# A change to a kernel

A Trainium2 kernel in raw Bass. Each change is traced through the code before it is run; then its result is given, and at the end why.

## The inputs

The reference program's inputs, by name, type and shape:

~~~text
x: float32 [64, 64, 256]
ctx_2048: float32 [64, 64, 256]
L0_attn_Wq: float32 [256, 2048]
L0_attn_Wk: float32 [256, 512]
L0_attn_Wv: float32 [256, 512]
L0_attn_Wo: float32 [2048, 256]
L0_xattn_wq: float32 [256, 2048]
L0_xattn_wk: float32 [256, 512]
L0_xattn_wv: float32 [256, 512]
L0_xattn_wo: float32 [2048, 256]
L0_xattn_wk_ctx: float32 [256, 512]
L0_xattn_wv_ctx: float32 [256, 512]
L0_xattn_q_norm_w: float32 [128]
L0_xattn_k_norm_w: float32 [128]
L0_ffn_w_gate: float32 [1024, 256]
L0_ffn_w_up: float32 [1024, 256]
L0_ffn_w_down: float32 [256, 1024]
L1_attn_q_weight: float32 [256, 256]
L1_attn_k_weight: float32 [256, 256]
L1_attn_v_weight: float32 [256, 256]
L1_attn_o_weight: float32 [256, 256]
L1_attn_q_bias: float32 [256]
L1_attn_k_bias: float32 [256]
L1_attn_v_bias: float32 [256]
L1_attn_o_bias: float32 [256]
L1_xattn_Wq: float32 [256, 256]
L1_xattn_Wk: float32 [64, 256]
L1_xattn_Wv: float32 [64, 256]
L1_xattn_Wfc: float32 [256, 256]
L1_xattn_bfc: float32 [256]
L1_ffn_input2: float32 [256, 256]
L1_ffn_scale: float32 []
L1_ffn_scale1: float32 []
~~~

## The kernel

This version passes the check below. Parts that the changes do not touch are left out, as marked.

~~~python
import concourse.bass as bass
from concourse import mybir
from contextlib import ExitStack
F32 = mybir.dt.float32
F32R = mybir.dt.float32r
BF16 = mybir.dt.bfloat16
FP8 = mybir.dt.float8e4
ALU = mybir.AluOpType
ACT = mybir.ActivationFunctionType
AX = mybir.AxisListType
D = 256
C = D // 128
S = 64
# ... lines 14 to 16 left out
RMS_EPS = 1e-6
def nth(turn, per_turn, k, unit=1):
    return turn * (per_turn * unit) + (k * unit + 1)
def hold(engine, passed):
    engine.sem_inc(passed, 1)
def product(pe, out, left, right, start, stop):
    pe.matmul(out, left[0], right[0], start=start, stop=False)
    pe.matmul(out, left[0], right[1], start=False, stop=False)
    return pe.matmul(out, left[1], right[0], start=False, stop=stop)
def parts(split):
    return split(0), split(1)
# ... lines 28 to 31 left out
def split_high(act, piece, high_ready):
    high, low, full = piece
    act.copy(high, full).then_inc(high_ready, 1)
# ... lines 35 to 44 left out
class Shared:
    def __init__(self, nc, ctx, t, turns):
        self.nc, self.t, self.turns = nc, t, turns
        self.x = ctx.enter_context(nc.sbuf_tensor("sh_x", [128, NT, D], F32))
        self.bank = [ctx.enter_context(nc.psum_tensor(f"bank{b}", [128, 512], F32)) for b in range(8)]
        self.ident = ctx.enter_context(nc.sbuf_tensor("sh_ident", [128, 128], F32))
        self.minus_half = ctx.enter_context(nc.sbuf_tensor("sh_minus_half", [128, 8], F32))
        self.passed_dve = nc.alloc_semaphore("sh_passed_dve")
# ... lines 53 to 57 left out
        self.shift = ctx.enter_context(nc.sbuf_tensor("sh_shift", [128, 2], F32))
# ... lines 59 to 87 left out
def self_attention_block(nc, sh):
    t = sh.t
    H, G, HD = 16, 4, 128
    R = H // G
    T2 = 256
    NB = T2 // S
    SCALE = float(HD) ** -0.5
    with ExitStack() as ctx:
        def sb(name, shape, dt=F32):
            return ctx.enter_context(nc.sbuf_tensor("a_" + name, shape, dt))
        def sem(name):
            s = nc.alloc_semaphore("a_" + name)
            looped.append(s)
            return s
# ... lines 102 to 108 left out
        xT = sb("xT", [128, 2, C, T2], F32R)
        kT = sb("kT", [128, G, T2])
        v = sb("v", [128, 2, G * HD])
        qT = sb("qT", [128, G, NB, R, S])
        probs = sb("probs", [128, 2, 512])
        mx = sb("mx", [128, 2, 8])
        sums = sb("sums", [128, 2, 8])
        rs = sb("rs", [128, 2, 8])
        pT = sb("pT", [128, 2, 2, 2, 2 * R // 2, S])
        with nc.sbuf_tensor("a_stage", [128, 2, C * H * HD], F32) as stage:
# ... lines 119 to 125 left out
        bA, bS, bP, bO, bY = sh.bank[0:2], sh.bank[2], sh.bank[3], sh.bank[4:6], sh.bank[6:8]
        pieces = to_split(wk, folded_k, 1) + to_split(wq, folded_q, C) + to_split(wv, full_v, 1) + to_split(wo, full_o, 1)
        w_loaded = [nc.alloc_semaphore(f"a_w_loaded{n}") for n in range(4)]
        tables_loaded = nc.alloc_semaphore("a_tables_loaded")
        w_folded = nc.alloc_semaphore("a_w_folded")
        w_high = nc.alloc_semaphore("a_w_high")
# ... lines 132 to 143 left out
        scores_used = sem("scores_used")
        exp_ready = sem("exp_ready")
        sum_ready = sem("sum_ready")
# ... lines 147 to 149 left out
        pT_taken = sem("pT_taken")
# ... lines 151 to 272 left out
        def _(dve):
# ... lines 274 to 303 left out
            def maximum(i, g):
                dve.wait_ge(scores_ready, nth(i, G, g + 1))
                sc = bS[:, :].rearrange("p (a k) -> p a k", k=S)
                dve.tensor_reduce(mx[:, g % 2, :], sc, AX.X, ALU.max).then_inc(max_ready, 1)
                dve.wait_ge(max_ready, nth(i, G, g + 1))
                dve.tensor_tensor(probs[:, g % 2, :].rearrange("p (a k) -> p a k", k=S), sc,
                                  mx[:, g % 2, :].unsqueeze(2).to_broadcast([128, 8, S]), ALU.subtract).then_inc(scores_used, 1)
            def total(i, g):
                dve.wait_ge(exp_ready, nth(i, G, g + 1))
                dve.tensor_reduce(sums[:, g % 2, :], probs[:, g % 2, :].rearrange("p (a k) -> p a k", k=S),
                                  AX.X, ALU.add).then_inc(sum_ready, 1)
                dve.wait_ge(sum_ready, nth(i, G, g + 1))
                dve.reciprocal(rs[:, g % 2, :], sums[:, g % 2, :]).then_inc(rs_ready, 1)
            def low_o(i, g):
                heads = slice(g * R, (g + 1) * R)
                for r in range(2):
                    rows = slice(r * 128, (r + 1) * 128)
                    dve.wait_ge(o_taken, nth(i, 2 * G, 2 * g + r + 1))
                    dve.tensor_tensor(oT[:, 1, heads, rows].rearrange("p h (b q) -> p b h q", b=2),
                                      bO[r][:, :].rearrange("p (b h q) -> p b h q", b=2, h=R),
                                      oT[:, 0, heads, rows].bitcast(F32).rearrange("p h (b q) -> p b h q", b=2), ALU.subtract).then_inc(o_low, 1)
            def turn(now, before):
# ... lines 326 to 343 left out
                if before is not None:
                    low_o(before, G - 1)
                    residual_stats(dve, sh, before, 2, [b[:, 0:D] for b in bY], y_ready, res_ready, stats_ready, meanvar_ready, norm_done)
# ... lines 347 to 351 left out
        def _(act):
            for n, piece in enumerate(pieces[:-1]):
                if n <= C:
                    act.wait_ge(w_folded, 2 * C + 2 * n)
                else:
                    act.wait_ge(w_loaded[2], 16)
                split_high(act, piece, w_high)
            def high_x(i):
                act.wait_ge(xT_loaded, nth(i, 1, 1, 16))
                act.wait_ge(proj_ready, nth(i, 12, 0))
                act.copy(xT[:, 0], xT_in[:, :, :]).then_inc(x_high, 1)
            def take_v(i, r):
                act.wait_ge(proj_ready, nth(i, 12, 10 + r + 1))
                act.wait_ge(o_ready, nth(i, 2 * G, 0))
                act.copy(v[:, r, :], bA[r][:, :]).then_inc(proj_act, 1)
            def exponent(i, g):
                act.wait_ge(scores_used, nth(i, G, g + 1))
                act.activation(probs[:, g % 2, :], probs[:, g % 2, :], ACT.Exp, scale=SCALE).then_inc(exp_ready, 1)
            def take_pT(i, g):
                act.wait_ge(pT_ready, nth(i, G, g + 1))
                for b in range(2):
                    keys = slice(b * S, (b + 1) * S)
                    last = act.copy(pT[keys, g % 2, :, b, :, :].rearrange("p r h q -> p r (h q)"),
                                    bP[keys, :].rearrange("p (r n) -> p r n", r=2))
                last.then_inc(pT_taken, 1)
            def take_o(i, g):
                for r in range(2):
                    act.wait_ge(o_ready, nth(i, 2 * G, 2 * g + r + 1))
                    act.copy(oT[:, 0, g * R:(g + 1) * R, r * 128:(r + 1) * 128].rearrange("p h (b q) -> p b h q", b=2),
                             bO[r][:, :].rearrange("p (b h q) -> p b h q", b=2, h=R)).then_inc(o_taken, 1)
# ... lines 382 to 402 left out
        def _(pool):
            pool.memset(sh.minus_half[:, :], -0.5).then_inc(zeroed, 1)
            pool.memset(pT[:, :, :, :, :, :].rearrange("p a b c d e -> p (a b c d e)"), 0.0).then_inc(zeroed, 1)
            pool.wait_ge(zeroed, 2)
            split_on_pool(pool, pieces[-1], w_loaded[3], wo_step)
            pool.wait_ge(x_loaded, 16)
            with pool.Fori(0, n_turns) as i:
                for g in range(G):
                    pool.wait_ge(rs_ready, nth(i, G, g + 1))
                    pr = probs[:, g % 2, :].rearrange("p (a k) -> p a k", k=S)
                    pool.tensor_tensor(pr, pr, rs[:, g % 2, :].unsqueeze(2).to_broadcast([128, 8, S]), ALU.mult).then_inc(probs_ready, 1)
                normalise(pool, sh, i, 2, meanvar_ready, norm_step, norm_done)
def cross_attention_block(nc, sh):
    t = sh.t
    H, G, HD = 16, 4, 128
    R = H // G
    HALF = HD // 2
    SCALE = 1.0 / float(HD) ** 0.5
    KC, K, Q = 0, 1, 2
    NU = 2 + G
    VC, V = NU, NU + 1
    N_PROJ = NU + 2
    with ExitStack() as ctx:
        looped = []
        def sb(name, shape, dt=F32):
            return ctx.enter_context(nc.sbuf_tensor("b_" + name, shape, dt))
        def sem(name):
            s = nc.alloc_semaphore("b_" + name)
            looped.append(s)
            return s
        wq = sb("wq", [128, 2, C, H * HD], F32R)
        wk = sb("wk", [128, 2, C, G * HD], F32R)
        wv = sb("wv", [128, 2, C, G * HD], F32R)
        wkc = sb("wkc", [128, 2, C, G * HD], F32R)
        wvc = sb("wvc", [128, 2, C, G * HD], F32R)
        wo = sb("wo", [128, 2, H, D], F32R)
# ... lines 439 to 451 stand in the diff
        rows = sb("rows", [128, NU, 512])
# ... lines 453 to 471 stand in the diff
        tables_loaded = nc.alloc_semaphore("b_tables_loaded")
        masks_ready = nc.alloc_semaphore("b_masks_ready")
        tables = nc.alloc_semaphore("b_tables")
        ctx_loaded = sem("ctx_loaded")
        ctx_high = sem("ctx_high")
        ctx_low = sem("ctx_low")
        x_low = sem("x_low")
# ... lines 479 to 501 stand in the diff
        pT_taken = sem("pT_taken")
        o_ready = sem("o_ready")
        o_taken = sem("o_taken")
        y_ready = sem("y_ready")
        res_ready, stats_ready, meanvar_ready = sem("res_ready"), sem("stats_ready"), sem("meanvar_ready")
# ... lines 507 to 512 stand in the diff
                  + to_split(wv, flat[:, C * G * HD:].rearrange("p (c n) -> p c n", c=C), 1)
                  + to_split(wq, full_q, C) + to_split(wo, full_o, 1))
        block = ctx.enter_context(nc.Block())
        @block.sync
        def _(sp):
# ... lines 518 to 520 left out
            for n, name in enumerate(("wk_ctx", "wv_ctx", "wk", "wv")):
                sp.dma_start(pieces[n][2], t["L0_xattn_" + name].rearrange("(c p) n -> p c n", p=128)).then_inc(w_loaded[n], 16)
            for n, name in enumerate(("q_norm_w", "k_norm_w")):
                sp.dma_start(norm_w[:, n, :], t["L0_xattn_" + name].rearrange("(a n) -> a n", a=1).to_broadcast([128, HD])).then_inc(tables_loaded, 16)
            sp.dma_start(cos, t["cos_rows"]).then_inc(tables_loaded, 16)
            sp.dma_start(sin, t["sin_rows"]).then_inc(tables_loaded, 16)
            sp.dma_start(probs[:, 0, :], t["causal"]).then_inc(tables_loaded, 16)
            for c in range(C):
                sp.dma_start(full_q[:, c], t["L0_xattn_wq"][c * 128:(c + 1) * 128, :]).then_inc(w_loaded[4 + c], 16)
            sp.dma_start(full_o, t["L0_xattn_wo"].rearrange("(h p) n -> p h n", p=128)).then_inc(w_loaded[4 + C], 16)
# ... lines 531 to 533 left out
        @block.tensor
        def _(pe):
            pe.wait_ge(w_ready, len(pieces) - 1)
            pe.wait_ge(masks_ready, 2)
            def turn_x(i):
# ... lines 539 to 576 stand in the diff
            def weigh_values(i, g):
                pe.wait_ge(pT_taken, nth(i, G, g + 1))
                pe.wait_ge(v_taken, nth(i, 2, 2))
                pe.wait_ge(o_low, nth(i, G, g))
                for b in range(2):
                    last = pe.matmul(bO[:, b * 256:(b + 1) * 256], v[:, b, g * HD:(g + 1) * HD],
                                     pT[:, g % 2, b].rearrange("p h q -> p (h q)"), start=True, stop=True)
                last.then_inc(o_ready, 1)
            def project_out(i, g):
# ... lines 586 to 588 left out
                for h in range(g * R, (g + 1) * R):
                    last = product(pe, bY[:, 0:D], parts(lambda a: oT[:, a, h, :]), parts(lambda a: wo[:, a, h, :]),
# ... lines 591 to 593 left out
            def turn(now, before):
                if before is not None:
                    scores(before, 0)
                if now is not None:
                    turn_x(now)
                    pe.wait_ge(ctx_low, nth(now, 1, 1))
                    project(now, KC, ctxT, wkc)
                    pe.wait_ge(x_low, nth(now, 1, 1))
                    project(now, K, xT, wk)
                    q_proj(now, 0)
                for g in range(1, G):
# ... lines 605 to 607 left out
                    if now is not None:
                        q_proj(now, g)
                    if before is not None:
                        weigh_values(before, g - 1)
                        if g >= 2:
# ... lines 613 to 633 stand in the diff
                turn(i, i - 1)
            turn(None, sh.turns - 1)
        @block.vector
        def _(dve):
            for n, piece in enumerate(pieces[:-1]):
                split_low(dve, piece, n, w_high, w_ready)
            dve.wait_ge(tables_loaded, 16 * N_TABLES)
            for n in range(2):
                dve.tensor_tensor(rope_a[:, n, :], cos, norm_w[:, n, :], ALU.mult).then_inc(tables, 1)
                for a in range(2):
                    dve.tensor_tensor(rope_b[:, n, a * HALF:(a + 1) * HALF], sin[:, a * HALF:(a + 1) * HALF],
                                      norm_w[:, n, (1 - a) * HALF:(2 - a) * HALF], ALU.mult).then_inc(tables, 1)
            dve.wait_ge(tables, 6)
            def low_ctx(i):
                dve.wait_ge(ctx_high, nth(i, 1, 1))
# ... lines 649 to 655 stand in the diff
                heads = slice(g * R, (g + 1) * R)
                dve.tensor_tensor(oT[:, 1, heads].rearrange("p h (b q) -> p b h q", b=2),
# ... lines 658 to 706 stand in the diff
                    low_ctx(now)
                if before is not None:
# ... lines 709 to 730 stand in the diff
            split_low(dve, pieces[-1], len(pieces) - 1, w_high, w_ready)
            with dve.Fori(1, sh.turns) as i:
                turn(i, i - 1)
            turn(None, sh.turns - 1)
        @block.scalar
        def _(act):
            for n, piece in enumerate(pieces[:-1]):
# ... lines 738 to 744 stand in the diff
                act.copy(x_in[:, :].rearrange("p (a n) -> p a n", a=1), sh.x[:, bass.ds(i, 1), :]).then_inc(x_in_ready, 1)
            def high_ctx(i):
                act.wait_ge(ctx_loaded, nth(i, 1, 1, 16))
                act.wait_ge(proj_ready, nth(i, N_PROJ, 0))
                act.copy(ctxT[:, 0], ctx_in[:, :, :]).then_inc(ctx_high, 1)
# ... lines 750 to 776 stand in the diff
                         bP[:, :].rearrange("p (a b n) -> p a b n", a=2, b=2)).then_inc(pT_taken, 1)
            def take_o(i, g):
                act.wait_ge(o_ready, nth(i, G, g + 1))
                act.copy(oT[:, 0, g * R:(g + 1) * R, :].rearrange("p h (b q) -> p b h q", b=2),
                         bO[:, :].rearrange("p (b h q) -> p b h q", b=2, h=R)).then_inc(o_taken, 1)
            def turn(now, before):
# ... lines 783 to 788 left out
                if now is not None:
                    square(now, KC)
                    square(now, K)
                    square(now, Q)
                for g in range(1, G):
                    if before is not None:
                        take_pT(before, g - 1)
                        exponent(before, g)
                    if now is not None:
# ... lines 798 to 811 stand in the diff
                turn(i, i - 1)
# ... lines 813 to 843 stand in the diff
            with pool.Fori(1, sh.turns) as i:
                turn(i, i - 1)
            turn(None, sh.turns - 1)
def gated_mlp_block(nc, sh):
    t = sh.t
    F = 1024
    J = F // 128
    with ExitStack() as ctx:
        looped = []
        def sb(name, shape, dt=F32):
            return ctx.enter_context(nc.sbuf_tensor("c_" + name, shape, dt))
        def sem(name):
            s = nc.alloc_semaphore("c_" + name)
            looped.append(s)
            return s
# ... lines 859 to 862 left out
        pieces = (to_split(wg, full[0][:, :].rearrange("p (c n) -> p c n", c=C), 1)
                  + to_split(wu, full[1][:, :].rearrange("p (c n) -> p c n", c=C), 1)
                  + to_split(wd, full[2][:, :].rearrange("p (j n) -> p j n", j=J), 1))
        x_in = sb("x_in", [128, 2, D])
        xT = sb("xT", [128, 2, C, 256], F32R)
# ... lines 868 to 870 left out
        bA, bT, bY = sh.bank[0:3], sh.bank[3], sh.bank[6:8]
        w_loaded = [nc.alloc_semaphore(f"c_w_loaded{n}") for n in range(3)]
        w_high = nc.alloc_semaphore("c_w_high")
# ... lines 874 to 891 left out
        def _(sp):
            for s in looped:
                sp.sem_inc(s, 1)
            for n, name in enumerate(("w_gateT", "w_upT", "w_downT")):
                sp.dma_start(pieces[n][2], t[name].rearrange("(c p) n -> p c n", p=128)).then_inc(w_loaded[n], 16)
        @block.tensor
        def _(pe):
            def turn_x(i):
                pe.wait_ge(x_in_ready, nth(i, 1, 1))
                pe.wait_ge(x_low, nth(i, 1, 0))
                for r in range(2):
                    for c in range(C):
                        last = pe.transpose(bT[:, c * 256 + r * 128:c * 256 + (r + 1) * 128],
                                            x_in[:, r, c * 128:(c + 1) * 128], sh.ident[:, :])
                last.then_inc(turned, 1)
            def gate_up(i, j):
# ... lines 908 to 910 left out
                for k, w in ((0, wg), (1, wu)):
                    for c in range(C):
                        last = product(pe, bA[j % 3][:, k * 256:(k + 1) * 256], parts(lambda a: w[:, a, c, j * 128:(j + 1) * 128]),
                                       parts(lambda a: xT[:, a, c, :]), start=(c == 0), stop=(c == C - 1))
                last.then_inc(gu_ready, 1)
            def down(i, j):
# ... lines 917 to 919 left out
                for r in range(2):
                    last = product(pe, bY[r][:, 0:D], parts(lambda a: hT[:, a, j, r * 128:(r + 1) * 128]), parts(lambda a: wd[:, a, j, :]),
# ... lines 922 to 943 left out
        def _(dve):
            def low_x(i):
                dve.wait_ge(x_high, nth(i, 1, 1))
                dve.tensor_tensor(xT[:, 1], bT[:, :].rearrange("p (c n) -> p c n", c=C), xT[:, 0].bitcast(F32), ALU.subtract).then_inc(x_low, 1)
            def gated(i, j):
                dve.wait_ge(silu_ready, nth(i, J, j + 1))
                dve.wait_ge(h_low, nth(i, J, max(j - 1, 0)))
                dve.tensor_tensor(h[:, j % 2, :], silu[:, j % 2, :], bA[j % 3][:, 256:512], ALU.mult).then_inc(h_ready, 1)
            def low_h(i, j):
                dve.wait_ge(h_high, nth(i, J, j + 1))
                dve.tensor_tensor(hT[:, 1, j, :], h[:, j % 2, :], hT[:, 0, j, :].bitcast(F32), ALU.subtract).then_inc(h_low, 1)
# ... lines 955 to 1012 left out
        self.sh, self.count = sh, count
        self.scaled, self.halved, self.squared = (sb(f"{name}_{k}", [128, 512]) for k in ("scaled", "halved", "squared"))
# ... lines 1015 to 1020 left out
        self.step = sem(name + "_step")
# ... lines 1022 to 1057 left out
def fp8_matmul_block(nc, sh):
    t = sh.t
    with ExitStack() as ctx:
        looped = []
        def sb(name, shape, dt=F32):
            return ctx.enter_context(nc.sbuf_tensor("f_" + name, shape, dt))
        def once(name):
            return nc.alloc_semaphore("f_" + name)
        def sem(name):
            s = once(name)
            looped.append(s)
            return s
# ... lines 1070 to 1073 left out
        x_in = sb("x_in", [128, 2, D])
# ... lines 1075 to 1077 left out
        bT, bY = sh.bank[0], sh.bank[6:8]
        w_loaded, scales_loaded = once("w_loaded"), once("scales_loaded")
# ... lines 1080 to 1170 left out
        if all(a is not None for a in args):
            step(*args)
    return maybe
class NarrowHeads:
    HEADS, W = 32, 8
# ... lines 1176 to 1178 left out
    SCALE = float(W) ** -0.5
    def __init__(self, nc, sh, ctx, prefix, k_split):
        self.nc, self.sh, self.k_split = nc, sh, k_split
        self.looped = []
        def sb(name, shape, dt=F32):
            return ctx.enter_context(nc.sbuf_tensor(prefix + name, shape, dt))
        def sem(name):
            s = nc.alloc_semaphore(prefix + name)
            self.looped.append(s)
            return s
        self.sb, self.sem = sb, sem
        self.bA, self.bS, self.bP, self.bO, self.bX = sh.bank[0:2], sh.bank[2:4], sh.bank[4], sh.bank[5:7], sh.bank[7]
        self.x_in = sb("x_in", [128, 2, D])
# ... lines 1192 to 1199 left out
        self.probs = sb("probs", [128, 4, 512])
        self.mx = sb("mx", [128, 2, 8])
# ... lines 1202 to 1212 left out
        self.v_taken = sem("v_taken")
# ... lines 1214 to 1216 left out
        self.scores_used = sem("scores_used")
        self.exp_ready = sem("exp_ready")
        self.pT_ready = sem("pT_ready")
        self.pT_taken = sem("pT_taken")
# ... lines 1221 to 1302 left out
    def turn_pe(self, pe, cur, back, front, after, context_ready, project_qk, project_v, project_out):
        S, PT, PV = (of_turn(lambda i, s, f=f: f(pe, i, s)) for f in (self.scores, self.turn_probs, self.weigh))
# ... lines 1305 to 1346 left out
    def softmax_start(self, dve, i, s):
        dve.wait_ge(self.scores_ready, nth(i, self.UNITS, s + 1))
        sc = self.bS[s % 2][:, :].rearrange("p (a k) -> p a k", k=S)
# ... lines 1350 to 1367 left out
    def take_q_stack(self, act, i, u):
# ... lines 1369 to 1372 left out
        src = self.bA[n % 2][:, :].rearrange("p (g r b q) -> p g r b q", g=2, r=2, b=2)
# ... lines 1374 to 1377 left out
    def take_k_stack(self, engine, i, u, heads, taken):
# ... lines 1379 to 1382 left out
        src = self.bA[n % 2][:, :].rearrange("p (g b k) -> p g b k", g=2, b=4)
        for h in heads:
            p = slice(32 * h, 32 * h + 32)
            copy = engine.copy if engine is self.nc.scalar else engine.tensor_copy
# ... lines 1387 to 1394 left out
    def take_v(self, act, i, width, repeat):
        act.wait_ge(self.v_ready, nth(i, 1, 1))
        act.wait_ge(self.o_ready, nth(i, self.UNITS, 0))
        for r in range(2):
            src = self.bX[:, r * width:(r + 1) * width]
            for b in range(2):
                rows = src[b * S:(b + 1) * S, :]
# ... lines 1402 to 1412 left out
    def take_turned(self, act, i, turned, dst, taken):
        act.wait_ge(turned, nth(i, 1, 1))
        act.copy(dst[:, :, :], self.bX[:, :].rearrange("p (c n) -> p c n", c=C)).then_inc(taken, 1)
# ... lines 1416 to 1454 left out
def grouped_cross_attention_block(nc, sh):
    t = sh.t
    with ExitStack() as ctx:
        att = NarrowHeads(nc, sh, ctx, "e_", lambda g: [(att.sel_k[:, g * 128:(g + 1) * 128], k_split[:, :])])
        sb, sem = att.sb, att.sem
# ... lines 1460 to 1463 left out
        bias = sb("bias", [128, D])
        xT = sb("xT", [128, C, 256])
# ... lines 1466 to 1472 left out
        w_loaded = nc.alloc_semaphore("e_w_loaded")
# ... lines 1474 to 1576 left out
class ChunkQuantiser:
    M = 8
    STEPS = 17
    def __init__(self, att, prefix):
        sb, sem = att.sb, att.sem
        self.passed = att.sh.passed_pool
        n = C * self.M
        self.hi, self.lo, self.bias = sb(prefix + "hi", [128, n]), sb(prefix + "lo", [128, n]), sb(prefix + "bias", [128, n])
# ... lines 1585 to 1588 left out
        self.scale, self.inv = sb(prefix + "scale", [128, n]), sb(prefix + "inv", [128, n])
        self.centred = sb(prefix + "centred", [128, C, 256])
        self.result, self.spread = sb(prefix + "result", [128, C, 256]), sb(prefix + "spread", [128, C, 256])
        self.step = sem(prefix + "step")
# ... lines 1593 to 1620 left out
    def scale_and_round(self, dve, i, powers, rounded, free):
# ... lines 1622 to 1641 left out
        for c in range(C):
            sc = self.scale[:, c * self.M:(c + 1) * self.M]
# ... lines 1644 to 1667 left out
def quantised_attention_block(nc, sh):
    t = sh.t
    with ExitStack() as ctx:
# ... lines 1671 to 1673 left out
        sb, sem = att.sb, att.sem
# ... lines 1675 to 1683 left out
        xT = sb("xT", [128, C, 256])
# ... lines 1685 to 1691 left out
        w_loaded = nc.alloc_semaphore("d_w_loaded")
# ... lines 1693 to 1765 left out
        def _(dve):
            dve.wait_ge(rows_loaded, 64)
            rows = w_rows[:, :, :, :].rearrange("p m c n -> p (m c) n")
# ... lines 1769 to 1823 left out
        def _(act):
# ... lines 1825 to 1828 left out
            def take_projections(i):
                for m, hi in ((0, att.q_hi), (1, k_hi)):
                    act.wait_ge(att.a_ready, nth(i, att.N_A, m + 1))
                    act.wait_ge(att.q_split, nth(i, 2, 0))
                    for c in range(C):
                        last = act.activation(full[:, m, c, :], att.bA[m][:, c * 256:(c + 1) * 256], ACT.Identity,
                                              bias=b_cols[:, m, c:c + 1])
# ... lines 1836 to 1868 left out
        sh = Shared(nc, ctx, t, turns)
# ... lines 1870 to 1889 left out
    causal = np.zeros((2, S, 4, 2, S), np.float32)
# ... lines 1891 to 1930 left out
~~~

## The check

Each version is built for the chip and then run in the instruction-level simulator with its race detector on. The run must end, and the outputs must be finite and agree with the reference within bounds. A version can fail by a data race, a semaphore race, a deadlock, NaN or inf, wrong values, a read of memory that it has not written, or a refusal by the build. The simulator fills memory that was never written with NaN and refuses most reads of bytes that still belong to an earlier tile.

## Change 1, to the kernel above

~~~diff
--- before.py
+++ after.py
@@ -439,13 +439,12 @@
         norm_w = sb("norm_w", [128, 2, HD])
         rope_a = sb("rope_a", [128, 2, HD])
         rope_b = sb("rope_b", [128, 2, HD])
-        causal = sb("causal", [128, 512], BF16)
+        causal = sb("causal", [128, 4, S], BF16)
         ident16 = sb("ident16", [128, 128], BF16)
         x_in = sb("x_in", [128, D])
         xT = sb("xT", [128, 2, C, 128], F32R)
         ctx_in = sb("ctx_in", [128, C, 128])
         ctxT = sb("ctxT", [128, 2, C, 128], F32R)
-        raw = sb("raw", [128, 3, 512])
         squares = sb("squares", [128, 2, 512])
         with nc.sbuf_tensor("b_stage_q", [128, C, H * HD], F32) as stage:
             full_q = stage[:, :, :]
@@ -453,19 +452,21 @@
         kT = sb("kT", [128, G, 2, 2, S])
         swapped = sb("swapped", [128, 2, 512])
         cos, sin = swapped[:, 0, 0:HD], swapped[:, 1, 0:HD]
-        ss = sb("ss", [128, 2, G])
-        rms = sb("rms", [128, 2, G])
+        ss = sb("ss", [128, NU, R])
+        rms = sb("rms", [128, NU, R])
+        q_scale = sb("q_scale", [128, G, 2, 2])
         qT = sb("qT", [128, G, 2, R, S])
         v = sb("v", [128, 2, G * HD])
         probs = sb("probs", [128, 2, 512])
         mx = sb("mx", [128, 2, R])
+        shift = sb("shift", [128, 2, R])
         sums = sb("sums", [128, 2, R])
         rs = sb("rs", [128, 2, R])
         pT = sb("pT", [128, 2, 2, R, S])
         with nc.sbuf_tensor("b_stage_o", [128, H, D], F32) as stage:
             full_o = stage[:, :, :]
         oT = sb("oT", [128, 2, H, 128], F32R)
-        bA, bT, bS, bP, bO, bY = sh.bank[0:2], sh.bank[2:4], sh.bank[4], sh.bank[5], sh.bank[6], sh.bank[7]
+        bA, bT, bS, bP, bO, bY = sh.bank[0:3], sh.bank[3], sh.bank[4], sh.bank[5], sh.bank[6], sh.bank[7]
         w_loaded = [nc.alloc_semaphore(f"b_w_loaded{n}") for n in range(5 + C)]
         w_high = nc.alloc_semaphore("b_w_high")
         w_ready = nc.alloc_semaphore("b_w_ready")
@@ -479,23 +480,22 @@
         o_low = sem("o_low")
         x_in_ready = sem("x_in_ready")
         proj_ready = sem("proj_ready")
-        proj_taken = sem("proj_taken")
         v_taken = sem("v_taken")
         squared = sem("squared")
-        roped_part = sem("roped_part")
         roped = sem("roped")
-        POOL_ADDS = (K, Q, Q + 1)
-        PARTS = [1, 3, 3, 3, 4, 4]
+        added = sem("added")
+        ADDED = (K, Q, Q + 1, Q + 2, Q + 3)
         ss_ready = sem("ss_ready")
-        rms_step = sem("rms_step")
+        ms_ready = sem("ms_ready")
+        rms_ready = sem("rms_ready")
+        q_scale_ready = sem("q_scale_ready")
         normed = sem("normed")
         turned = sem("turned")
         turned_taken = sem("turned_taken")
         scores_ready = sem("scores_ready")
         max_ready = sem("max_ready")
-        scores_used = sem("scores_used")
+        shift_ready = sem("shift_ready")
         exp_ready = sem("exp_ready")
-        sum_ready = sem("sum_ready")
         rs_ready = sem("rs_ready")
         probs_ready = sem("probs_ready")
         pT_ready = sem("pT_ready")
@@ -507,6 +507,8 @@
         norm_step, norm_done = sem("norm_step"), sem("norm_done")
         N_TABLES = 5
         flat = qT[:, :, :, :, :].rearrange("p g b r q -> p (g b r q)")
+        def turn_bank(unit):
+            return bP if unit in (Q + 1, Q + 3) else bT
         pieces = (to_split(wkc, pT[:, :, :, :, :].rearrange("p a b h q -> p (a b h q)").rearrange("p (c n) -> p c n", c=C), 1)
                   + to_split(wvc, squares[:, :, :], 1)
                   + to_split(wk, flat[:, 0:C * G * HD].rearrange("p (c n) -> p c n", c=C), 1)
@@ -539,38 +541,50 @@
                 pe.wait_ge(x_in_ready, nth(i, 1, 1))
                 pe.wait_ge(turned_taken, nth(i, NU + 1, 0))
                 for c in range(C):
-                    last = pe.transpose(bT[0][:, c * 128:(c + 1) * 128], x_in[:, c * 128:(c + 1) * 128], sh.ident[:, :])
+                    last = pe.transpose(bT[:, c * 128:(c + 1) * 128], x_in[:, c * 128:(c + 1) * 128], sh.ident[:, :])
                 last.then_inc(turned, 1)
             def project(i, n, xt, w):
-                pe.wait_ge(proj_taken, nth(i, NU, max(n - 1, 0)))
                 if n < 2:
-                    pe.wait_ge(v_taken, nth(i, 2, 0))
+                    pe.wait_ge(v_taken, nth(i, 2, n - 1) if n else nth(i - 1, 2, 1))
+                else:
+                    pe.wait_ge(roped, nth(i, NU, max(n - 2, 0)))
                 for c in range(C):
-                    last = product(pe, bA[n % 2][:, :], parts(lambda a: xt[:, a, c, :]), parts(lambda a: w[:, a, c, :]),
+                    last = product(pe, bA[n % 3][:, :], parts(lambda a: xt[:, a, c, :]), parts(lambda a: w[:, a, c, :]),
                                    start=(c == 0), stop=(c == C - 1))
                 last.then_inc(proj_ready, 1)
             def q_proj(i, g):
                 project(i, Q + g, xT, wq[:, :, :, g * R * HD:(g + 1) * R * HD])
-            def turn_unit(i, unit):
-                j = 1 + unit
-                pe.wait_ge(normed, nth(i, NU, unit + 1))
-                pe.wait_ge(turned_taken, nth(i, NU + 1, j - 1))
+            def turn_unit(i, unit, before):
+                if unit < Q:
+                    pe.wait_ge(normed, nth(i, 2, unit + 1))
+                else:
+                    pe.wait_ge(added, nth(i, 5, unit))
+                if unit <= Q:
+                    pe.wait_ge(turned_taken, nth(i, NU + 1, unit + 1))
+                elif unit == Q + 1:
+                    if before is not None:
+                        pe.wait_ge(pT_taken, nth(before, G, G))
+                else:
+                    pe.wait_ge(turned_taken, nth(i, NU + 1, unit))
                 for h in range(R):
-                    last = pe.transpose(bT[j % 2][:, h * 128:(h + 1) * 128], rows[:, unit, h * 128:(h + 1) * 128], sh.ident[:, :])
+                    last = pe.transpose(turn_bank(unit)[:, h * 128:(h + 1) * 128], rows[:, unit, h * 128:(h + 1) * 128], sh.ident[:, :])
                 last.then_inc(turned, 1)
             def scores(i, g):
                 pe.wait_ge(turned_taken, nth(i, NU + 1, 1 + Q + g + 1))
-                pe.wait_ge(scores_used, nth(i, G, g))
-                pe.matmul(bS[:, :], ident16[:, :], causal[:, :], start=True, stop=False)
+                pe.wait_ge(exp_ready, nth(i, G, g))
+                pe.matmul(bS[:, :].rearrange("p (a o k) -> p a o k", o=2, k=S)[:, :, 1, :], ident16[:, :], causal[:, :, :],
+                          start=True, stop=False, skip_group_check=True)
                 for p in range(2):
                     for b in range(2):
                         o = (2 * p + b) * 128
                         last = pe.matmul(bS[:, o:o + 128], qT[:, g, b, 2 * p:2 * p + 2, :].rearrange("p h q -> p (h q)"),
-                                         kT[:, g, b].rearrange("p a k -> p (a k)"), start=False, stop=(p + b == 2))
+                                         kT[:, g, b].rearrange("p a k -> p (a k)"), start=False, stop=(p + b == 2), skip_group_check=True)
                 last.then_inc(scores_ready, 1)
             def transpose_probs(i, g):
                 pe.wait_ge(probs_ready, nth(i, G, g + 1))
                 pe.wait_ge(pT_taken, nth(i, G, g))
+                if g == 0:
+                    pe.wait_ge(turned_taken, nth(i, NU + 1, NU + 1))
                 for j in range(4):
                     last = pe.transpose(bP[:, j * 128:(j + 1) * 128], probs[:, g % 2, j * 128:(j + 1) * 128], sh.ident[:, :])
                 last.then_inc(pT_ready, 1)
@@ -613,21 +627,23 @@
                             project_out(before, g - 2)
                 if now is not None:
                     project(now, VC, ctxT, wvc)
+                    turn_unit(now, KC, before)
                     project(now, V, xT, wv)
+                    turn_unit(now, K, before)
                 if before is not None:
                     transpose_probs(before, G - 1)
                     weigh_values(before, G - 1)
+                if now is not None:
+                    turn_unit(now, Q, before)
+                if before is not None:
                     project_out(before, 2)
                 if now is not None:
-                    turn_unit(now, KC)
-                    turn_unit(now, K)
-                    turn_unit(now, Q)
-                    turn_unit(now, Q + 1)
-                    turn_unit(now, Q + 2)
+                    turn_unit(now, Q + 1, before)
+                    turn_unit(now, Q + 2, before)
                 if before is not None:
                     project_out(before, 3)
                 if now is not None:
-                    turn_unit(now, Q + 3)
+                    turn_unit(now, Q + 3, before)
             turn(0, None)
             pe.wait_ge(w_ready, len(pieces))
             with pe.Fori(1, sh.turns) as i:
@@ -649,7 +665,7 @@
                 dve.tensor_tensor(ctxT[:, 1], ctx_in[:, :, :], ctxT[:, 0].bitcast(F32), ALU.subtract).then_inc(ctx_low, 1)
             def low_x(i):
                 dve.wait_ge(turned_taken, nth(i, NU + 1, 1))
-                dve.tensor_tensor(xT[:, 1], bT[0][:, 0:D].rearrange("p (c n) -> p c n", c=C), xT[:, 0].bitcast(F32),
+                dve.tensor_tensor(xT[:, 1], bT[:, 0:D].rearrange("p (c n) -> p c n", c=C), xT[:, 0].bitcast(F32),
                                   ALU.subtract).then_inc(x_low, 1)
             def low_o(i, g):
                 dve.wait_ge(o_taken, nth(i, G, g + 1))
@@ -658,49 +674,55 @@
                                   bO[:, :].rearrange("p (b h q) -> p b h q", b=2, h=R),
                                   oT[:, 0, heads].bitcast(F32).rearrange("p h (b q) -> p b h q", b=2), ALU.subtract).then_inc(o_low, 1)
             def rope(i, unit):
-                src = raw[:, unit % 3, :]
+                src = bA[unit % 3][:, :]
                 slot = rows[:, unit, :]
-                dve.wait_ge(proj_taken, nth(i, NU, unit + 1))
+                dve.wait_ge(squared, nth(i, NU, unit + 1))
                 dve.wait_ge(turned, nth(i, NU + 1, 0))
-                dve.wait_ge(normed, nth(i, NU, max(unit - 1, 0)))
                 if unit == KC:
                     dve.tensor_tensor(slot.rearrange("p (h e) -> p h e", h=R), src.rearrange("p (h e) -> p h e", h=R),
-                                      norm_w[:, 1, :].unsqueeze(1).to_broadcast([128, R, HD]), ALU.mult).then_inc(roped_part, 1)
+                                      norm_w[:, 1, :].unsqueeze(1).to_broadcast([128, R, HD]), ALU.mult).then_inc(roped, 1)
                     return
                 w = 1 if unit == K else 0
+                dve.wait_ge(added, nth(i, 5, max(unit - 2, 0)))
                 dve.tensor_tensor(slot.rearrange("p (h e) -> p h e", h=R), src.rearrange("p (h e) -> p h e", h=R),
-                                  rope_a[:, w, :].unsqueeze(1).to_broadcast([128, R, HD]), ALU.mult).then_inc(roped_part, 1)
+                                  rope_a[:, w, :].unsqueeze(1).to_broadcast([128, R, HD]), ALU.mult)
                 sw = swapped[:, unit % 2, :].rearrange("p (h a e) -> p h a e", a=2, e=HALF)
                 sr = src.rearrange("p (h a e) -> p h a e", a=2, e=HALF)
                 for a in range(2):
-                    dve.tensor_tensor(sw[:, :, a, :], sr[:, :, 1 - a, :],
-                                      rope_b[:, w, a * HALF:(a + 1) * HALF].unsqueeze(1).to_broadcast([128, R, HALF]),
-                                      ALU.mult).then_inc(roped_part, 1)
-                if unit not in POOL_ADDS:
-                    dve.wait_ge(roped_part, nth(i, sum(PARTS), sum(PARTS[:unit + 1]) - 1))
-                    dve.tensor_tensor(slot, slot, swapped[:, unit % 2, :], ALU.add).then_inc(roped_part, 1)
+                    last = dve.tensor_tensor(sw[:, :, a, :], sr[:, :, 1 - a, :],
+                                             rope_b[:, w, a * HALF:(a + 1) * HALF].unsqueeze(1).to_broadcast([128, R, HALF]), ALU.mult)
+                last.then_inc(roped, 1)
             def sum_squares(i, unit):
-                dve.wait_ge(squared, nth(i, NU, unit + 1))
-                dve.tensor_reduce(ss[:, unit % 2, :], squares[:, unit % 2, :].rearrange("p (h e) -> p h e", h=R),
+                if unit == KC:
+                    dve.wait_ge(ms_ready, nth(i, 4, 0))
+                dve.tensor_reduce(ss[:, unit, :], squares[:, unit % 2, :].rearrange("p (h e) -> p h e", h=R),
                                   AX.X, ALU.add).then_inc(ss_ready, 1)
             def take_v(i, own):
                 dve.wait_ge(proj_ready, nth(i, N_PROJ, VC + own + 1))
                 dve.wait_ge(o_ready, nth(i, G, 0))
                 for b in range(2):
-                    last = dve.tensor_copy(v[own * S:(own + 1) * S, b, :], bA[(VC + own) % 2][b * S:(b + 1) * S, :])
+                    last = dve.tensor_copy(v[own * S:(own + 1) * S, b, :], bA[(VC + own) % 3][b * S:(b + 1) * S, :])
                 last.then_inc(v_taken, 1)
             def maximum(i, g):
                 dve.wait_ge(scores_ready, nth(i, G, g + 1))
                 sc = bS[:, :].rearrange("p (a k) -> p a k", k=128)
                 dve.tensor_reduce(mx[:, g % 2, :], sc, AX.X, ALU.max).then_inc(max_ready, 1)
                 dve.wait_ge(max_ready, nth(i, G, g + 1))
-                dve.tensor_tensor(probs[:, g % 2, :].rearrange("p (a k) -> p a k", k=128), sc,
-                                  mx[:, g % 2, :].unsqueeze(2).to_broadcast([128, R, 128]), ALU.subtract).then_inc(scores_used, 1)
+                if g == 0:
+                    dve.wait_ge(q_scale_ready, nth(i, 1, 1))
+                hold(dve, sh.passed_dve)
+                dve.scalar_tensor_tensor(out=shift[:, g % 2, :], in0=mx[:, g % 2, :], scalar=-1.0,
+                                         in1=q_scale[:, g, :, :].rearrange("p a b -> p (a b)"),
+                                         op0=ALU.mult, op1=ALU.mult).then_inc(shift_ready, 1)
+            def spread_q(i):
+                dve.wait_ge(rms_ready, nth(i, 4, 4))
+                for h in range(2):
+                    for b in range(2):
+                        last = dve.tensor_copy(q_scale[h * S:(h + 1) * S, :, :, b],
+                                               rms[b * S:(b + 1) * S, Q:NU, :].rearrange("p g (a h) -> p g a h", h=2)[:, :, :, h])
+                last.then_inc(q_scale_ready, 1)
             def total(i, g):
                 dve.wait_ge(exp_ready, nth(i, G, g + 1))
-                dve.tensor_reduce(sums[:, g % 2, :], probs[:, g % 2, :].rearrange("p (a k) -> p a k", k=128),
-                                  AX.X, ALU.add).then_inc(sum_ready, 1)
-                dve.wait_ge(sum_ready, nth(i, G, g + 1))
                 dve.reciprocal(rs[:, g % 2, :], sums[:, g % 2, :]).then_inc(rs_ready, 1)
             def turn(now, before):
                 if now is not None:
@@ -709,22 +731,24 @@
                     maximum(before, 0)
                 if now is not None:
                     low_x(now)
-                if before is not None:
-                    total(before, 0)
                 for n in range(NU):
+                    if before is not None and 3 <= n:
+                        maximum(before, n - 2)
                     if now is not None:
                         rope(now, n)
-                    if before is not None and n >= 2:
-                        low_o(before, n - 2)
-                    if before is not None and 0 < n < G:
-                        maximum(before, n)
-                    if now is not None:
                         sum_squares(now, n)
-                    if before is not None and 0 < n < G:
-                        total(before, n)
+                    if before is not None and n == 0:
+                        total(before, 0)
+                    if before is not None and 3 <= n:
+                        total(before, n - 2)
+                        low_o(before, n - 3)
                 if now is not None:
                     take_v(now, 0)
                     take_v(now, 1)
+                if before is not None:
+                    low_o(before, 3)
+                if now is not None:
+                    spread_q(now)
                 if before is not None:
                     residual_stats(dve, sh, before, 1, [bY[:, 0:D]], y_ready, res_ready, stats_ready, meanvar_ready, norm_done)
             turn(0, None)
@@ -738,7 +762,7 @@
                 act.wait_ge(w_loaded[n], 16)
                 split_high(act, piece, w_high)
             act.wait_ge(tables_loaded, 16 * N_TABLES)
-            act.copy(causal[:, :], probs[:, 0, :]).then_inc(masks_ready, 1)
+            act.copy(causal[:, :, :], probs[:, 0, :].rearrange("p (a o k) -> p a o k", o=2, k=S)[:, :, 1, :]).then_inc(masks_ready, 1)
             act.copy(ident16[:, :], sh.ident[:, :]).then_inc(masks_ready, 1)
             def copy_x(i):
                 act.wait_ge(turned, nth(i, NU + 1, 0))
@@ -750,27 +774,28 @@
             def take_x(i):
                 act.wait_ge(turned, nth(i, NU + 1, 1))
                 act.wait_ge(proj_ready, nth(i, N_PROJ, 0))
-                act.copy(xT[:, 0], bT[0][:, 0:D].rearrange("p (c n) -> p c n", c=C)).then_inc(turned_taken, 1)
+                act.copy(xT[:, 0], bT[:, 0:D].rearrange("p (c n) -> p c n", c=C)).then_inc(turned_taken, 1)
             def square(i, unit):
                 act.wait_ge(proj_ready, nth(i, N_PROJ, unit + 1))
-                act.wait_ge(ss_ready, nth(i, NU, max(unit - 2, 0)))
-                act.copy(raw[:, unit % 3, :], bA[unit % 2][:, :]).then_inc(proj_taken, 1)
-                act.wait_ge(proj_taken, nth(i, NU, unit + 1))
                 act.wait_ge(ss_ready, nth(i, NU, max(unit - 1, 0)))
-                act.activation(squares[:, unit % 2, :], raw[:, unit % 3, :], ACT.Square).then_inc(squared, 1)
+                act.activation(squares[:, unit % 2, :], bA[unit % 3][:, :], ACT.Square).then_inc(squared, 1)
             def take_turned(i, unit):
                 j = 1 + unit
                 act.wait_ge(turned, nth(i, NU + 1, j + 1))
                 act.wait_ge(scores_ready, nth(i, G, 0))
-                src = bT[j % 2][:, :].rearrange("p (h b q) -> p h b q", h=R, b=2)
+                src = turn_bank(unit)[:, :].rearrange("p (h b q) -> p h b q", h=R, b=2)
                 if unit < Q:
                     last = act.copy(kT[:, :, :, unit, :], src)
                 else:
                     last = act.copy(qT[:, unit - Q].rearrange("p b h q -> p h b q"), src)
                 last.then_inc(turned_taken, 1)
             def exponent(i, g):
-                act.wait_ge(scores_used, nth(i, G, g + 1))
-                act.activation(probs[:, g % 2, :], probs[:, g % 2, :], ACT.Exp, scale=SCALE).then_inc(exp_ready, 1)
+                act.wait_ge(shift_ready, nth(i, G, g + 1))
+                for a in range(R):
+                    keys = slice(a * 128, (a + 1) * 128)
+                    last = act.activation(probs[:, g % 2, keys], bS[:, keys], ACT.Exp, bias=shift[:, g % 2, a:a + 1],
+                                          scale=q_scale[:, g, a // 2, a % 2:a % 2 + 1], accum_out=sums[:, g % 2, a:a + 1])
+                last.then_inc(exp_ready, 1)
             def take_pT(i, g):
                 act.wait_ge(pT_ready, nth(i, G, g + 1))
                 act.copy(pT[:, g % 2].rearrange("p b (a h) q -> p a b (h q)", a=2),
@@ -798,14 +823,17 @@
                         square(now, Q + g)
                     if before is not None:
                         take_o(before, g - 1)
+                if before is None:
+                    act.wait_ge(w_loaded[-1], 16)
+                    split_high(act, pieces[-1], w_high)
+                if now is not None:
+                    take_turned(now, KC)
+                    take_turned(now, K)
                 if before is not None:
                     take_pT(before, G - 1)
                     take_o(before, G - 1)
-                if before is None:
-                    act.wait_ge(w_loaded[-1], 16)
-                    split_high(act, pieces[-1], w_high)
-                if now is not None:
-                    for unit in range(NU):
+                if now is not None:
+                    for unit in range(Q, NU):
                         take_turned(now, unit)
             turn(0, None)
             with act.Fori(1, sh.turns) as i:
@@ -813,31 +841,44 @@
             turn(None, sh.turns - 1)
         @block.gpsimd
         def _(pool):
-            def norm(i, unit):
-                u = unit % 2
-                pool.wait_ge(roped_part, nth(i, sum(PARTS), sum(PARTS[:unit + 1])))
-                if unit in POOL_ADDS:
-                    pool.tensor_tensor(rows[:, unit, :], rows[:, unit, :], swapped[:, u, :], ALU.add).then_inc(roped, 1)
-                pool.wait_ge(ss_ready, nth(i, NU, unit + 1))
+            def add(i, unit):
+                pool.wait_ge(roped, nth(i, NU, unit + 1))
+                pool.tensor_tensor(rows[:, unit, :], rows[:, unit, :], swapped[:, unit % 2, :], ALU.add).then_inc(added, 1)
+            def rsqrt_mean(i, units, step, weight, eps):
+                u = slice(units[0], units[-1] + 1)
+                n = len(units) * R
+                pool.wait_ge(ss_ready, nth(i, NU, units[-1] + 1))
                 hold(pool, sh.passed_pool)
-                pool.tensor_scalar(rms[:, u, :], ss[:, u, :], 1.0 / HD, RMS_EPS, ALU.mult, ALU.add).then_inc(rms_step, 1)
-                pool.wait_ge(rms_step, nth(i, 2 * NU, 2 * unit + 1))
-                pool.tensor_tensor(rms[:, u, :], rms[:, u, :], sh.minus_half[:, 0:R], ALU.pow).then_inc(rms_step, 1)
-                pool.wait_ge(rms_step, nth(i, 2 * NU, 2 * unit + 2))
-                if unit in POOL_ADDS:
-                    pool.wait_ge(roped, nth(i, len(POOL_ADDS), POOL_ADDS.index(unit) + 1))
+                ms = rms[:, u, :].rearrange("p u h -> p (u h)")
+                pool.tensor_scalar(ms, ss[:, u, :].rearrange("p u h -> p (u h)"), weight, eps, ALU.mult, ALU.add).then_inc(ms_ready, 1)
+                pool.wait_ge(ms_ready, nth(i, 4, step + 1))
+                pool.tensor_tensor(ms, ms, sh.minus_half[:, 0:n], ALU.pow).then_inc(rms_ready, 1)
+                pool.wait_ge(rms_ready, nth(i, 4, step + 1))
+            def norm_k(i, unit):
+                rsqrt_mean(i, (unit,), unit, 1.0 / HD, RMS_EPS)
+                if unit == K:
+                    pool.wait_ge(added, nth(i, 5, 1))
                 r = rows[:, unit, :].rearrange("p (h e) -> p h e", h=R)
-                pool.tensor_tensor(r, r, rms[:, u, :].unsqueeze(2).to_broadcast([128, R, HD]), ALU.mult).then_inc(normed, 1)
+                pool.tensor_tensor(r, r, rms[:, unit, :].unsqueeze(2).to_broadcast([128, R, HD]), ALU.mult).then_inc(normed, 1)
             def norm_probs(i, g):
                 pool.wait_ge(rs_ready, nth(i, G, g + 1))
                 pr = probs[:, g % 2, :].rearrange("p (a k) -> p a k", k=128)
                 pool.tensor_tensor(pr, pr, rs[:, g % 2, :].unsqueeze(2).to_broadcast([128, R, 128]), ALU.mult).then_inc(probs_ready, 1)
             def turn(now, before):
                 for n in range(NU):
-                    if before is not None and n < G:
-                        norm_probs(before, n)
+                    if before is not None and (n == 1 or n >= 4):
+                        norm_probs(before, max(n - 3, 0))
                     if now is not None:
-                        norm(now, n)
+                        if n != KC:
+                            add(now, n)
+                        if n < Q:
+                            norm_k(now, n)
+                        if n == Q + 1:
+                            rsqrt_mean(now, (Q, Q + 1), 2, 1.0, RMS_EPS * HD)
+                if before is not None:
+                    norm_probs(before, 3)
+                if now is not None:
+                    rsqrt_mean(now, (Q + 2, Q + 3), 3, 1.0, RMS_EPS * HD)
                 if before is not None:
                     normalise(pool, sh, before, 1, meanvar_ready, norm_step, norm_done)
             turn(0, None)
~~~

### Trace

1. Hunks in order.
 - Buffers: causal becomes [128,4,64]; raw is removed; ss and rms become [128,6,4]; q_scale and shift are added. bA becomes banks 0-2 and bT bank 3.
 - Semaphores: proj_taken, roped_part, rms_step, scores_used and sum_ready go. added, ms_ready, rms_ready, q_scale_ready and shift_ready come, all through `sem(...)`, hence looped.
 - `turn_bank` sends units Q+1 and Q+3 to bP.
 - PE: new waits in project, turn_unit, scores and transpose_probs; turn order changed.
 - DVE: rope reads bA directly; maximum makes a shift; spread_q is new; total is only a reciprocal.
 - ACT: square reads bA; exponent reads bS with per-row bias, scale and accum_out.
 - Pool: add, rsqrt_mean and norm_k replace norm.

2. Do the new tensors disturb the staging overlays? stage_q holds 2*2048 = 4096 floats. The next tensors are rows (6*512 = 3072) and kT (4*2*2*64 = 1024), together 4096, so swapped, with cos and sin, starts past it. stage_o holds 4096 floats, and oT is 2*16*128 = 4096. The resized ss, rms and q_scale lie between these. Removing raw frees 6 KiB, so space is no concern.

3. bA with three banks. Units 0..7 use banks 0,1,2,0,1,2,0,1. For n >= 2, `roped, nth(i, NU, max(n - 2, 0))`: n=3 needs one rope (KC, bank 0), n=5 three (Q, bank 2), n=6 four (Q+1, bank 0), n=7 five (Q+2, bank 1). n=2 needs all of the last turn, whose unit 5 held bank 2. n=0 waits v_taken for nth(i-1,2,1) = 2i, that is VC of turn i-1 taken from bank 0; at i=0 the value is 0, met at once. n=1 waits 2i+1, V taken from bank 1. Rope waits squared, so ACT has left the bank before DVE reads it, and roped covers both readers.

4. bT and bP. KC writes bT after turned_taken count 1 (take_x); low_x also reads bT, but PE already passed `pe.wait_ge(x_low, nth(now, 1, 1))`. K waits for 2, Q for 3, Q+2 for 4 (x, KC, K, Q) and Q+3 for 5 (Q+1 out of bP). Q+1 waits for all four pT_taken of before. transpose_probs at g=0 waits for all seven turned_taken of its own turn, covering Q+3. Each hand-over of bP is covered.

5. Mask matmul: start=True now addresses only the o=1 columns. Do the o=0 columns add onto old scores? The Trainium skill's PSUM page says a first_mm clears the bits of the whole 2 KiB bank in the quadrants written, so the following start=False matmuls overwrite at o=0 and add at o=1. The host table `(2, S, 4, 2, S)` has the same (a, o, k) order; its fill is left out, with zeros at o=0 implied by this split.

6. Arithmetic. rsqrt_mean for Q gives (sum + 128*eps)^-0.5 = rms * SCALE, exactly the removed factors. Score partitions are h*64+q and column block a = 2p+b; q_scale[h*64+q, g, p, b] = rms[b*64+q, Q+g, 2p+h], which is spread_q's `(a h)` split. The exponent's `a // 2, a % 2` picks p, b. shift = -mx*q_scale, and the scale is positive, so the maximum is kept. minus_half has 8 columns and n is at most 8. An ACTIVATE takes [128,1] bias and scale pointers and an accumulator output by the ScalarE page. Rope has one PSUM input per instruction, and Pool touches only SBUF.

7. Small buffers.
 - q_scale of the new turn is written after total(before,3), which waits the fourth exp_ready, so ACT has finished reading; the first shift waits q_scale_ready i+2, and the increments reach i+2.
 - ss: at KC, `ms_ready, nth(i, 4, 0)` covers all four Pool reads of the last turn.
 - rms for Q is rewritten only after ss_ready of the next turn, which DVE signals after spread_q.
 - shift and sums of slot g%2: total(g) waits exp_ready g before maximum(g+2) issues.
 - probs: exponent(g) follows take_pT(g-1) on ACT, whose pT_ready comes after PE's reads of slot g-2.
 - swapped: rope waits `added, nth(i, 5, max(unit - 2, 0))`; unit 3 needs 1, which is K; unit 2 needs all of the last turn.
 - squares: two slots under ss_ready unit-1, correct.

8. Same-engine dependencies. Pool's pow waits ms_ready, its row multiply waits rms_ready, and K's multiply waits added. DVE's shift waits max_ready. norm_k(KC) has no roped wait, yet ss_ready for KC is raised by a DVE instruction issued after rope KC, on a strict FIFO engine. Counts per turn are roped 6, added 5 (unit index matches), normed 2, ms and rms 4, all matching.

9. Deadlock, a middle turn; lines 605-607 and 783-788 are left out, and scores(g) with transpose_probs(g-1), and exponent(0) on ACT, are taken from context. scores 0, maximum 0, exponent 0, total 0 (after rope KC). Pool norm_probs(0) at n=1 needs only KC done. PE g=1: scores 1 after exponent 0, transpose 0, q_proj 3 (one rope), weigh 0. ACT: take_pT 0, exponent 1 needs maximum 1, issued on DVE before rope 3; then square 3 and take_o 0. DVE rope 3, total 1, low_o 0. Pool add 3, step 2, norm_probs 1 at n=4. g=2 and g=3 repeat: rope 4 needs square 4, whose projection precedes weigh 1.

10. Tail: KC and K turn; ACT takes both before take_pT(3), and PE issues both before transpose 3. `scores_ready, nth(i, G, 0)` needs only scores of before, already issued. weigh 3 needs low_o 2, done at n=5. take_v needs o_ready 4, then low_o 3, then project_out 3; Q+2 waits for take_turned(Q), which follows take_o(3), needing weigh 3 only. spread_q needs Pool step 3, before normalise. No cycle appears. Turn 0 with no before, and the last turn with no now, drop waits in matched pairs.

11. Weighing: no fault found. The riskiest new accesses are PE's Q+1 write into bP, closed by `pe.wait_ge(pT_taken, nth(before, G, G))`, and the partial start matmul, closed by bank-wide clearing. Residual doubt lies with unseen lines and builder checks on the strided mask output. The forecast is a pass.

Verdict before the run: it passes the check (chance of passing: 80 in 100).

### Result

The version passed the check. It also gave the right result on a Trainium2 chip.

## Why change 1 passed

A near version failed with a data race:

~~~text
RaceCondition: Serialization hazard (Pool instruction with Q7 core 0 reading SBUF partitions 64-79 then Pool instruction with Q7 core 4 reading SBUF partitions 64-79): the earlier instruction is Pool instruction #211 and engine Pool is only synchronized with Pool instructions through #207 when the current instruction issues; two Q7 cores both reading, or both writing, the same 16 SBUF partitions at the same time can corrupt data and hang the Pool engine (seen on trn2 hardware). Make the Pool engine wait for the earlier instruction's completion before it issues the current one.
Earlier instruction:
[cut]
~~~

From that version to this one:

~~~diff
--- before.py
+++ after.py
@@ -710,9 +710,16 @@
                 dve.wait_ge(max_ready, nth(i, G, g + 1))
                 if g == 0:
-                    dve.wait_ge(q_scale_ready, nth(i, 4, 4))
+                    dve.wait_ge(q_scale_ready, nth(i, 1, 1))
                 hold(dve, sh.passed_dve)
                 dve.scalar_tensor_tensor(out=shift[:, g % 2, :], in0=mx[:, g % 2, :], scalar=-1.0,
                                          in1=q_scale[:, g, :, :].rearrange("p a b -> p (a b)"),
                                          op0=ALU.mult, op1=ALU.mult).then_inc(shift_ready, 1)
+            def spread_q(i):
+                dve.wait_ge(rms_ready, nth(i, 4, 4))
+                for h in range(2):
+                    for b in range(2):
+                        last = dve.tensor_copy(q_scale[h * S:(h + 1) * S, :, :, b],
+                                               rms[b * S:(b + 1) * S, Q:NU, :].rearrange("p g (a h) -> p g a h", h=2)[:, :, :, h])
+                last.then_inc(q_scale_ready, 1)
             def total(i, g):
                 dve.wait_ge(exp_ready, nth(i, G, g + 1))
@@ -741,4 +748,7 @@
                 if before is not None:
                     low_o(before, 3)
+                if now is not None:
+                    spread_q(now)
+                if before is not None:
                     residual_stats(dve, sh, before, 1, [bY[:, 0:D]], y_ready, res_ready, stats_ready, meanvar_ready, norm_done)
             turn(0, None)
@@ -851,9 +861,4 @@
                 r = rows[:, unit, :].rearrange("p (h e) -> p h e", h=R)
                 pool.tensor_tensor(r, r, rms[:, unit, :].unsqueeze(2).to_broadcast([128, R, HD]), ALU.mult).then_inc(normed, 1)
-            def spread_q(i):
-                for h in range(2):
-                    for b in range(2):
-                        pool.tensor_copy(q_scale[h * S:(h + 1) * S, :, :, b],
-                                         rms[b * S:(b + 1) * S, Q:NU, :].rearrange("p g (a h) -> p g a h", h=2)[:, :, :, h]).then_inc(q_scale_ready, 1)
             def norm_probs(i, g):
                 pool.wait_ge(rs_ready, nth(i, G, g + 1))
@@ -875,5 +880,4 @@
                 if now is not None:
                     rsqrt_mean(now, (Q + 2, Q + 3), 3, 1.0, RMS_EPS * HD)
-                    spread_q(now)
                 if before is not None:
                     normalise(pool, sh, before, 1, meanvar_ready, norm_step, norm_done)
~~~

The easiest place to break was the half-to-half move of `rms` into `q_scale`. The near version did it with four `pool.tensor_copy` calls. In a Pool compute instruction the cores count from the operand's start partition, so a copy reading `rms[b * S:(b + 1) * S, ...]` with b=1 has core 0 on partitions 64-79. A full-width Pool instruction from partition 0 has core 4 there.

The message gives the deciding rule: two Q7 cores may not both read the same 16 partitions unless Pool waits for the earlier instruction. Synchronisation through #207 and the blame on #211 fit four unwaited copies, the last with h=1, b=1 (likely); the later instruction is not named.

Here `dve.tensor_copy` does the move, so Pool has none of these offset operands. `dve.wait_ge(rms_ready, nth(i, 4, 4))` demands 4i+5, all four `pow` results. The single `last.then_inc(q_scale_ready, 1)` matches `nth(i, 1, 1)`, which is i+2. `total(before, 3)`, earlier on DVE, waits for the old turn's last exponent, so `q_scale` is free. The simulator and the chip run both passed.

The trace in hindsight. The forecast was right. Steps 6 and 7 decide most: the index map of `q_scale`, and its hand-over at i+2, recount correctly. Step 1 lists `spread_q` under DVE, but the trace never asked whether the half-partition move is safe on that engine or would be on Pool, so the hazard of the near version was not weighed.

Step 9 is false at "needs only KC done": `norm_probs(0)` also waits for `rs_ready`, raised by `total(0)`; the order still closes. The other counts hold.

Steps 9 and 10 rest on left-out turn lines, and step 5 on the unseen causal fill. The run settles these doubts, and that of the strided mask output.

To carry over. When a change moves data between partition halves, check which engine does it: on Pool, an operand starting at partition 64 puts core 0 where core 4 works in a full-width instruction, and where both read or both write those partitions, a completion wait or an explicit drain is needed between them.
